# A change to a kernel

A Trainium2 kernel in raw Bass. Each change is traced through the code before it is run; then its result is given, and at the end why.

## The inputs

From the reference program:

~~~python
kernel_name = 'mk_vit_tower_cls_d2_tok_img768_r4_e0205b'
~~~

The reference program's inputs, by name, type and shape:

~~~text
x: float32 [16, 3, 128, 128]
cls_tok: float32 [1, 1, 192]
L0_tok_w_patch: float32 [768, 192]
L0_tok_b_patch: float32 [192]
L0_tok_g1: float32 [192]
L0_tok_beta1: float32 [192]
L0_tok_w_qkv: float32 [192, 2304]
L0_tok_w_out: float32 [768, 192]
L0_tok_b_out: float32 [192]
L0_tok_g2: float32 [192]
L0_tok_beta2: float32 [192]
L0_tok_w_ff1: float32 [192, 768]
L0_tok_b_ff1: float32 [768]
L0_tok_w_ff2: float32 [768, 192]
L0_tok_b_ff2: float32 [192]
L0_attn_W_attn: float32 [192, 576]
L0_attn_b_attn: float32 [576]
L0_ffn_gumbel_weights: float32 [3]
L0_ffn_n1l_g: float32 [192]
L0_ffn_n1l_b: float32 [192]
L0_ffn_n1s_g: float32 [192]
L0_ffn_n1s_b: float32 [192]
L0_ffn_w_qkv: float32 [192, 576]
L0_ffn_w_proj: float32 [192, 192]
L0_ffn_b_proj: float32 [192]
L0_ffn_n2l_g: float32 [192]
L0_ffn_n2l_b: float32 [192]
L0_ffn_n2s_g: float32 [192]
L0_ffn_n2s_b: float32 [192]
L0_ffn_w_fc1: float32 [192, 768]
L0_ffn_b_fc1: float32 [768]
L0_ffn_w_fc2: float32 [768, 192]
L0_ffn_b_fc2: float32 [192]
L1_attn_x_r: float32 [6, 192]
L1_attn_x_w: float32 [6, 192]
L1_attn_x_k: float32 [6, 192]
L1_attn_x_v: float32 [6, 192]
L1_attn_x_a: float32 [6, 192]
L1_attn_x_g: float32 [6, 192]
L1_attn_w0: float32 [6, 192]
L1_attn_w1: float32 [6, 192, 64]
L1_attn_w2: float32 [6, 64, 192]
L1_attn_a0: float32 [6, 192]
L1_attn_a1: float32 [6, 192, 64]
L1_attn_a2: float32 [6, 64, 192]
L1_attn_v0: float32 [6, 192]
L1_attn_v1: float32 [6, 192, 32]
L1_attn_v2: float32 [6, 32, 192]
L1_attn_g1: float32 [6, 192, 128]
L1_attn_g2: float32 [6, 128, 192]
L1_attn_k_k: float32 [6, 192]
L1_attn_k_a: float32 [6, 192]
L1_attn_r_k: float32 [6, 3, 64]
L1_attn_W_r: float32 [6, 192, 192]
L1_attn_W_k: float32 [6, 192, 192]
L1_attn_W_v: float32 [6, 192, 192]
L1_attn_W_o: float32 [6, 192, 192]
L1_attn_ln_x_w: float32 [6, 192]
L1_attn_ln_x_b: float32 [6, 192]
L1_attn_ln1_w: float32 [6, 192]
L1_attn_ln1_b: float32 [6, 192]
L1_attn_ln2_w: float32 [6, 192]
L1_attn_ln2_b: float32 [6, 192]
L1_attn_c_x_k: float32 [6, 192]
L1_attn_W_ck: float32 [6, 192, 768]
L1_attn_W_cv: float32 [6, 768, 192]
L1_ffn_router_w: float32 [16, 192]
L1_ffn_router_b: float32 [16]
L1_ffn_corr_bias: float32 [16]
L1_ffn_gWg: float32 [16, 192, 96]
L1_ffn_gbg: float32 [16, 96]
L1_ffn_gWu: float32 [16, 192, 96]
L1_ffn_gbu: float32 [16, 96]
L1_ffn_gWd: float32 [16, 96, 192]
L1_ffn_gbd: float32 [16, 192]
L1_ffn_sWg: float32 [192, 192]
L1_ffn_sbg: float32 [192]
L1_ffn_sWu: float32 [192, 192]
L1_ffn_sbu: float32 [192]
L1_ffn_sWd: float32 [192, 192]
L1_ffn_sbd: float32 [192]
~~~

## The kernel

This version passes the check below. Parts that the changes do not touch are left out, as marked.

~~~python
from contextlib import ExitStack
D = 192
B = 16
HALVES = 2
S = 2
NB = B // HALVES // S
NTOK = 64
T = NTOK + 1
CT = NB * NTOK
C = NB * T
NH = 12
LAYERS = 6
NEXP = 16
NI = 96
HID_TILES = NEXP * NI // 128
GROUP = 6
PADM = 256
MAX_SIGNALS = 147
def semaphores(pool, names):
    names = names.split()
    assert len(set(names)) == len(names) <= len(pool)
    return dict(zip(names, pool)), range(pool[0].num, pool[0].num + len(names))
# ... lines 23 to 25 left out
        last = pe.matmul(out, w[:, 1, 128 * m:128 * m + 128], x[:, 1], start=False, stop=True)
# ... lines 27 to 32 left out
def build(nc, dram, stop=99):
# ... lines 34 to 40 left out
    with outer:
        def sbuf(ctx, name, *shape):
            return ctx.enter_context(nc.sbuf_tensor(name, [128, *shape], F32))
        def field(buf, fields, name):
            at = 0
            for n, shape in fields:
# ... lines 47 to 49 left out
                if n == name:
                    part = buf[:, at:at + size]
                    if len(shape) == 2:
                        part = part.rearrange("p (a b) -> p a b", a=shape[0])
                    if len(shape) == 3:
                        part = part.rearrange("p (a b c) -> p a b c", a=shape[0], b=shape[1])
                    return part
# ... lines 57 to 62 left out
        consts = sbuf(outer, "consts", width(CONST_FIELDS))
# ... lines 64 to 86 left out
        def norm_scalar(act, sm, p, xc, sq, stat, rstd, e=0):
# ... lines 88 to 91 left out
            for s in range(S):
# ... lines 93 to 95 left out
                act.activation(rstd(s), rstd(s), ACT.Exp, scale=-0.5).then_inc(sm[p + "_rstd"], 1)
        def affine_scalar(act, sm, p, xn, out, gain, shift):
            for s in range(S):
                act.wait_ge(sm[p + "_scaled"], s + 1)
                for m in range(2):
                    last = act.activation(out(s)[:, m], xn(s)[:, m], ACT.Identity,
                                          scale=gain[:, m:m + 1], bias=shift[:, m:m + 1])
                last.then_inc(sm[p + "_affine"], 1)
        NORM = "mean squared var centred rstd log scaled affine"
        def norm_sems(*prefixes):
            return " ".join(f"{p}_{n}" for p in prefixes for n in NORM.split()) + " "
        with ExitStack() as ctx:
            sm, used = semaphores(pool, "consts_in cleared")
            with nc.Block() as block:
                @block.sync
                def _(sp):
                    sp.dma_start(consts[:, :], dram["consts"][:, :]).then_inc(sm["consts_in"], 16)
                    sp.wait_ge(sm["consts_in"], 16)
                @block.vector
                def _(dve):
# ... lines 116 to 118 left out
            nc.all_engine_barrier(sems_to_clear=used)
        halves = outer.enter_context(nc.Fori(0, HALVES))
        half = halves
        with ExitStack() as ctx:
            wt = sbuf(ctx, "tok_weights", width(TOK_FIELDS))
            def w(name):
                return field(wt, TOK_FIELDS, name)
# ... lines 126 to 128 left out
            patches = sbuf(ctx, "patches", 6, S * CT)
# ... lines 130 to 135 left out
            k = sbuf(ctx, "k", 6, S, CT)
            vt = sbuf(ctx, "vt", S * NB, 6, 64)
            gl = sbuf(ctx, "gl", 6, S, CT)
            probs = sbuf(ctx, "probs", 2, 6, 2, NTOK)
            probsT = sbuf(ctx, "probsT", 2, 6, 128)
# ... lines 141 to 147 stand in the diff
                                  "projected t_partial t_new ff1_made gelu_done ff2_made h_part h_out cls_in")
            def stat(s):
                return psum[:, 4 + s, 0:CT]
            def scores(p):
                return psum[:, 2 * (p % 2):2 * (p % 2) + 2, 0:6 * NTOK].rearrange("p e (h k) -> p e h k", h=6)
            def pv(i):
                return probs[:, i].rearrange("p g e k -> p e g k")
# ... lines 155 to 174 stand in the diff
                    for s in range(S):
                        pe.wait_ge(sm["n1_affine"], s + 1)
                        for g in range(6):
                            if s:
                                pe.wait_ge(sm["q_copied" if g < 3 else "k_copied"], g % 3 + 1)
# ... lines 180 to 229 left out
                    pe.wait_ge(sm["w_mlp"], 16)
# ... lines 231 to 256 left out
                def _(dve):
# ... lines 258 to 266 left out
                    def shift(p):
# ... lines 268 to 310 left out
                def _(act):
                    for s in range(S):
                        act.wait_ge(sm["embedded"], s + 1)
                        for m in range(2):
                            last = act.activation(t[:, m, s], psum[:, 2 * s + m, 0:CT], ACT.Identity, bias=v("b_patch")[:, m:m + 1])
                        last.then_inc(sm["t_ready"], 1)
# ... lines 317 to 322 left out
                    def exponent(p):
                        act.wait_ge(sm["shifted"], p + 1)
                        act.activation(probs[:, p % 2].rearrange("p g e k -> p (g e k)"), probs[:, p % 2].rearrange("p g e k -> p (g e k)"), ACT.Exp, scale=64 ** -0.5).then_inc(sm["exp_done"], 1)
# ... lines 326 to 345 left out
            nc.all_engine_barrier(sems_to_clear=used)
        with ExitStack() as ctx:
            wt = sbuf(ctx, "relu_weights", width(RELU_FIELDS))
# ... lines 349 to 359 left out
            sm, used = semaphores(pool, "w_in " + norm_sems("n1") + "qk_made q_copied k_copied v_made v_copied "
# ... lines 361 to 365 left out
            with nc.Block() as block:
                @block.sync
                def _(sp):
                    sp.dma_start(wt[:, :], dram["relu"][:, :]).then_inc(sm["w_in"], 16)
                @block.tensor
                def _(pe):
# ... lines 372 to 401 left out
                    def turn(n):
# ... lines 403 to 419 left out
                def _(dve):
# ... lines 421 to 450 left out
                def _(act):
# ... lines 452 to 462 left out
            nc.all_engine_barrier(sems_to_clear=used)
        KEEP = (192, 96, 64)
        with ExitStack() as ctx:
            wt = sbuf(ctx, "ffn_weights", width(FFN_FIELDS))
# ... lines 467 to 491 left out
            sm, used = semaphores(pool, "w_in " + norm_sems("n1", "n2", "n3") + "merging merged qk_made q_copied k_copied "
# ... lines 493 to 501 left out
            with nc.Block() as block:
                @block.sync
                def _(sp):
                    sp.dma_start(own[:, :], dram["ffn_own"][bass.ds(half, 1)].rearrange("a p n -> p (a n)")).then_inc(sm["w_in"], 16)
                    sp.dma_start(wt[:, :], dram["ffn"][:, :]).then_inc(sm["w_in"], 16)
                @block.gpsimd
                def _(gps):
# ... lines 509 to 521 left out
                    for i in (1, 2):
                        n = KEEP[i]
                        c = coef[0:n, i:i + 1]
                        for out, whole in ((w_proj[0:n, 0, 0:n], w("w_proj")[0:n, 0, 0:n]), (b_proj[0:n, 0:1], w("b_proj")[0:n, 0:1]),
                                           (b_fc2[0:n, 0:1], w("b_fc2")[0:n, 0:1])):
                            part = merge[0:n, 0:out.shape[1]]
# ... lines 528 to 532 left out
                def _(pe):
# ... lines 534 to 564 left out
                    def turn(n):
# ... lines 566 to 595 left out
                    for s in range(S):
                        pe.wait_ge(sm["n3_affine"], s + 1)
                        for x in range(len(HID) + 2):
                            if x < len(HID):
# ... lines 600 to 602 left out
                                w1 = w("w_fc1")[:, :, 128 * m:128 * m + 128]
# ... lines 604 to 619 left out
                def _(dve):
# ... lines 621 to 630 left out
                    def shift(n):
# ... lines 632 to 678 left out
                def _(act):
# ... lines 680 to 687 left out
                    def exponent(n):
                        act.wait_ge(sm["shifted"], n + 1)
                        act.activation(probs[0:T, n % 2], probs[0:T, n % 2], ACT.Exp, scale=16 ** -0.5).then_inc(sm["exp_done"], 1)
# ... lines 691 to 709 left out
                    for s in range(S):
                        for x, (i, m) in enumerate(HID):
# ... lines 712 to 715 left out
            nc.all_engine_barrier(sems_to_clear=used)
        with ExitStack() as rwkv:
# ... lines 718 to 720 left out
            early = sbuf(rwkv, "early_weights", width(EARLY_FIELDS))
            late = sbuf(rwkv, "late_weights", width(LATE_FIELDS))
# ... lines 723 to 727 left out
            r, k, v, kf, gate, thw, tha, thv, kk, kb = [sbuf(rwkv, n, 2, S, C) for n in
                ("r", "k_raw", "v", "k_final", "gate", "tanh_w", "tanh_a", "tanh_v", "kk", "kk_a")]
            low = sbuf(rwkv, "low_rank", 4, S, C)
            hid = sbuf(rwkv, "mix_hidden", 6, S, C)
            logw, grow, shrink = [hid[:, 2 * n:2 * n + 2] for n in range(3)]
            ar = sbuf(rwkv, "ar", 2, S, NB, 2, 64)
            rk, rkr, y, bonus = mixed[2], mixed[3], mixed[4], mixed[5]
            bk = sbuf(rwkv, "bk", 2, S, NB // 2, 4, 64)
            vp = sbuf(rwkv, "v_packed", 2, S, NB, 64)
            gram = sbuf(rwkv, "gram", S, 6, 2, 2, 64)
            X_, XT, W_ = [sbuf(rwkv, n, S, 6, 64) for n in ("inverse", "inverseT", "lower")]
            nv = sbuf(rwkv, "nv", S, 6, 64)
# ... lines 740 to 756 left out
            with ExitStack() as ctx:
                sm, used = semaphores(pool, norm_sems("n0"))
                with nc.Block() as block:
                    @block.gpsimd
                    def _(gps):
                        for part in (vf, xn, thw, tha, thv, low):
                            gps.memset(part[:], 0.0)
                    @block.tensor
                    def _(pe):
                        norm_tensor(pe, sm, "n0", stream(H), stream(sq), stat)
                    @block.vector
                    def _(dve):
                        norm_vector(dve, sm, "n0", stream(H), stream(xc), stat, lambda s: rstd[:, 0, s], stream(x))
                    @block.scalar
                    def _(act):
                        norm_scalar(act, sm, "n0", stream(xc), stream(sq), stat, lambda s: rstd[:, 0, s])
# ... lines 773 to 795 stand in the diff
                    return (earlier, s) in groups and groups.index((earlier, s)) < groups.index((group, s))
                names = ("n1_sums n1_steps n1_squared n1_root n1_affine n2_sums n2_steps n2_squared n2_root n2_affine mix_steps rkv_made "
                         "r_copied k_copied v_copied inner_made w1_tanh a1_copied v1_copied g1_tanh first_steps g1_ready outer_made outer_tanh "
                         "g2_copied decay_steps decays k_squared head_sums kk_floor kk_root kk_ready k_gain k_final rk_ready rkr_ready "
                         "v_steps v_packed y_own bonus a_ready b_ready gram_made gram_steps v_turned v_turned_copied xt_ready x_ready "
                         "w_made w_ready dx_made nv_made nv_copied u_made u_copied y_made y_ready gn_sums gn_steps gn_squared gn_root "
                         "bonus_shifted gate_steps o_made x_att mix2_steps hid_made rk_factors relu_done hid_ready out_made x_new").split()
                sm, used = semaphores(pool, "early_in late_in derived " + " ".join(f"{n}_{s}" for s in range(S) for n in names))
                def waits(engine):
                    def wait(name, s, n=1):
                        engine.wait_ge(sm[f"{name}_{s}"], n)
                    return wait
                def signal(name, s):
                    return sm[f"{name}_{s}"], 1
# ... lines 810 to 824 left out
                with nc.Block() as block:
                    @block.sync
                    def _(sp):
                        wait = waits(sp)
                        if late_row is not None:
                            if ("C", 1) in groups:
                                wait("x_new", 1)
                            sp.dma_start(late[:, :], dram["late"][bass.ds(late_row, 1)].rearrange("a p n -> p (a n)")).then_inc(sm["late_in"], 16)
                        if early_row is not None:
# ... lines 834 to 836 left out
                            sp.dma_start(early[:, :], dram["early"][bass.ds(early_row, 1)].rearrange("a p n -> p (a n)")).then_inc(sm["early_in"], 16)
                            sp.wait_ge(sm["early_in"], 16)
                        if late_row is not None:
                            sp.wait_ge(sm["late_in"], 16)
                    @block.gpsimd
                    def _(gps):
                        wait = waits(gps)
                        for step, s in steps:
                            if step == "A mean" and s == 0:
# ... lines 846 to 849 left out
                            elif step == "A v1":
# ... lines 851 to 859 left out
                            elif step == "D rkr":
# ... lines 861 to 865 left out
                            elif step == "D ab":
# ... lines 867 to 872 left out
                    def _(pe):
# ... lines 874 to 891 left out
                        def square(s, n, left, right, made):
                            for h, bp, j, b in units():
                                q0, u = 64 * j, 2 * h + bp
                                last = pe.matmul(psum[q0:q0 + 64, 4 * s + n, 64 * u:64 * u + 64], left(q0, u, j), right(q0, u, j),
                                                 start=True, stop=True)
                            last.then_inc(*signal(made, s))
                        for step, s in steps:
                            if step == "A mean":
                                if follows("A", "C", s):
                                    wait("x_new", s)
                                sums(s, x, bank(s, 2), "n1_sums")
                            elif step == "A var":
# ... lines 904 to 917 left out
                            elif step == "A w1":
                                wait("mix_steps", s, 9)
                                wait("k_copied", s)
                                inner(s, "w1", 3, 64, 2, "inner_made")
                            elif step == "A a1":
                                wait("mix_steps", s, 11)
                                inner(s, "a1", 4, 64, 3, "inner_made")
                            elif step == "A v1":
                                wait("v_copied", s)
                                inner(s, "v1", 2, 32, 0, "inner_made")
                            elif step == "A g1":
                                wait("mix_steps", s, 13)
                                inner(s, "g1", 5, 128, 1, "inner_made")
                            elif step == "A w2":
                                wait("w1_tanh", s)
                                wait("a1_copied", s)
                                widen(s, "w2", 0, 2, "outer_made")
                            elif step == "A a2":
                                wait("v1_copied", s)
                                wait("g1_tanh", s)
                                widen(s, "a2", 1, 0, "outer_made")
                            elif step == "A v2":
                                wait("outer_tanh", s)
                                widen(s, "v2", 2, 2, "outer_made")
                            elif step == "A g2":
                                wait("g1_ready", s)
                                wait("outer_tanh", s, 2)
                                widen(s, "g2", 3, 0, "outer_made")
                            elif step == "D kk":
                                if follows("D", "A", s):
# ... lines 948 to 950 left out
                            elif step == "D rk":
                                if follows("D", "A", s):
                                    wait("rk_ready", s)
                                    wait("g2_copied", s)
                                head_sums(s, "heads", rk, 0, "head_sums")
                            elif step == "D rkr":
                                wait("rkr_ready", s)
                                wait("kk_floor", s)
                                head_sums(s, "heads", rkr, 2, "head_sums")
                            elif step == "B turn":
                                wait("v_packed", s)
                                wait("bonus", s)
                                for bp in range(2):
                                    for m, rows in enumerate((128, 64)):
# ... lines 965 to 968 left out
                            elif step == "B gram":
# ... lines 970 to 978 left out
                            elif step == "B nv":
                                wait("gram_steps", s)
                                wait("v_turned_copied", s)
                                square(s, 3, lambda q0, n, j: gram[64 - q0:128 - q0, s, n, j, 0],
                                       lambda q0, n, j: uv[64 - q0:128 - q0, s, j, n], "nv_made")
                            elif step[:3] == "B w":
                                wait("x_ready", s, int(step[3]))
                                square(s, 0, lambda q0, n, j: gram[q0:q0 + 64, s, n, j, 0], lambda q0, n, j: X_[q0:q0 + 64, s, n], "w_made")
                            elif step[:3] == "B x":
                                lv = int(step[3])
                                wait("w_ready", s, lv)
                                wait("xt_ready", s, lv)
                                if lv < 5:
# ... lines 992 to 994 left out
                            elif step == "B u":
                                wait("nv_copied", s)
                                wait("xt_ready", s, 6)
                                square(s, 3, lambda q0, n, j: XT[q0:q0 + 64, s, n], lambda q0, n, j: nv[q0:q0 + 64, s, n], "u_made")
                            elif step == "B y":
                                wait("u_copied", s)
                                for h, bp, j, b in units():
# ... lines 1002 to 1023 stand in the diff
                                m = int(step[5])
                                if m == 0:
                                    wait("mix2_steps", s, 2)
                                if m >= 2:
                                    wait("relu_done", s, m - 1)
                                project(pe, [bank(s, 2 + m % 2)], wl("W_ck")[:, :, 128 * m:128 * m + 128], xx[:, :, s]).then_inc(*signal("hid_made", s))
                            elif step == "C out":
                                for i in range(6):
                                    wait("hid_ready", s, i + 1)
                                    for m in range(2):
                                        last = pe.matmul(bank(s, m), wl("W_cv")[:, i, 128 * m:128 * m + 128], hid[:, i, s],
# ... lines 1035 to 1037 left out
                    def _(dve):
                        wait = waits(dve)
                        for step, s in steps:
                            if step == "A mean":
                                wait("n1_sums", s)
                                dve.tensor_tensor(xc[:, :, s], x[:, :, s], spread(bank(s, 2), 1, 2), ALU.subtract).then_inc(*signal("n1_steps", s))
                            elif step == "A scale":
                                wait("n1_root", s, 2)
                                dve.tensor_tensor(xc[:, :, s], xc[:, :, s], spread(rstd[:, 0, s], 1, 2), ALU.mult).then_inc(*signal("n1_steps", s))
                            elif step == "A shift":
                                wait("n1_affine", s)
                                dve.tensor_tensor(by_batch(xx[:, :, s]), xn[:, :, s, :, 0:T], tokens(s), ALU.subtract).then_inc(*signal("mix_steps", s))
                            elif step == "A mix":
                                wait("mix_steps", s)
                                for i, name in enumerate(("x_r", "x_k", "x_v", "x_w", "x_a", "x_g")):
# ... lines 1053 to 1058 left out
                            elif step == "A a1":
                                wait("inner_made", s, 2)
                                dve.tensor_copy(low[0:64, 1, s], psum[0:64, 4 * s + 3, 0:C]).then_inc(*signal("a1_copied", s))
                            elif step == "A v1":
                                wait("inner_made", s, 3)
                                dve.tensor_copy(low[0:32, 2, s], psum[0:32, 4 * s, 0:C]).then_inc(*signal("v1_copied", s))
                            elif step == "A g1":
                                wait("g1_tanh", s)
                                dve.tensor_scalar(low[:, 3, s], low[:, 3, s], 0.5, 0.5, ALU.mult, ALU.add).then_inc(*signal("g1_ready", s))
                            elif step == "A w2":
# ... lines 1069 to 1074 left out
                            elif step == "A a2":
# ... lines 1076 to 1080 left out
                                dve.tensor_tensor(rk[:, :, s], r[:, :, s], kf[:, :, s], ALU.mult).then_inc(*signal("rk_ready", s))
                            elif step == "A g2":
                                wait("outer_made", s, 4)
                                dve.tensor_copy(gate[:, :, s], banks(s, 0)).then_inc(*signal("g2_copied", s))
                            elif step == "D kk":
                                wait("head_sums", s)
                                dve.tensor_scalar(rstd[:, :, s], banks(s, 2), 1e-24, None, ALU.max).then_inc(*signal("kk_floor", s))
                            elif step == "D rk":
                                if follows("D", "A", s):
# ... lines 1090 to 1097 left out
                            elif step == "D rkr":
                                wait("kk_root", s, 2)
                                for m in range(2):
                                    last = dve.scalar_tensor_tensor(kk[:, m, s], k[:, m, s], ve("k_k")[:, m:m + 1], rstd[:, m, s], ALU.mult, ALU.mult)
# ... lines 1102 to 1104 left out
                            elif step == "D ab":
                                wait("kk_ready", s)
                                wait("decays", s)
                                dve.scalar_tensor_tensor(kb[:, :, s], tha[:, :, s], 1.0, kk[:, :, s], ALU.add, ALU.mult).then_inc(*signal("a_ready", s))
                                for m in range(2):
                                    dve.tensor_tensor(ar[:, m, s, :, 0], by_batch(kk[:, :, s])[:, m, :, 1:T], by_batch(shrink[:, :, s])[:, m, :, 0:64], ALU.mult)
# ... lines 1111 to 1114 left out
                            elif step == "B gram":
                                wait("gram_made", s)
                                for h in range(3):
                                    last = dve.tensor_tensor(gram[:, s, 2 * h:2 * h + 2].rearrange("p b j a t -> p b (j a t)"),
                                                             psum[:, 4 * s + h, :].rearrange("p (b n) -> p b n", b=2), spread(const("gram"), 1, 2), ALU.mult)
                                last.then_inc(*signal("gram_steps", s))
                                wait("gram_steps", s)
                                for j in range(2):
                                    q = slice(64 * j, 64 * j + 64)
                                    last = dve.tensor_tensor(XT[q, s], gram[q, s, :, j, 0], spread(const("first")[q], 1, 6), ALU.mult)
# ... lines 1125 to 1129 left out
                            elif step[:3] == "B w":
                                lv = int(step[3])
                                wait("w_made", s, lv)
                                dve.tensor_tensor(W_[:, s], block_of(s, 0), spread(const("level")[:, lv], 1, 6), ALU.mult).then_inc(*signal("w_ready", s))
                            elif step[:3] == "B x":
                                lv = int(step[3])
                                wait("dx_made", s, lv)
                                if lv < 5:
                                    dve.tensor_tensor(X_[:, s], X_[:, s], block_of(s, 1), ALU.add).then_inc(*signal("x_ready", s))
                                    wait("x_ready", s, lv + 1)
                                    dve.transpose(XT[:, s], X_[:, s]).then_inc(*signal("xt_ready", s))
                                else:
                                    dve.tensor_tensor(XT[:, s], XT[:, s], block_of(s, 1), ALU.add).then_inc(*signal("xt_ready", s))
                            elif step == "B y":
# ... lines 1144 to 1175 stand in the diff
                                for m in range(2):
                                    part = by_batch(xx[:, :, s])[:, m]
                                    last = dve.scalar_tensor_tensor(part, part, vl("c_x_k")[:, m:m + 1], tokens(s)[:, m], ALU.mult, ALU.add)
                                last.then_inc(*signal("mix2_steps", s))
                            elif step == "C out":
# ... lines 1181 to 1183 left out
                    def _(act):
                        wait = waits(act)
                        def inverse_root(s, p, src, out, e):
# ... lines 1187 to 1189 left out
                            act.activation(out, out, ACT.Exp, scale=-0.5).then_inc(*signal(p + "_root", s))
# ... lines 1191 to 1193 left out
                        def affine(s, p, gain, shift):
                            wait(p + "_steps", s, 2)
                            for m in range(2):
                                last = act.activation(tokens(s)[:, m], by_batch(xc[:, :, s])[:, m], ACT.Identity,
                                                      scale=gain[:, m:m + 1], bias=shift[:, m:m + 1])
                            last.then_inc(*signal(p + "_affine", s))
                        def half_tanh(s, i, n, out):
                            wait("outer_made", s, i + 1)
                            for m in range(2):
                                last = act.activation(out[:, m, s], bank(s, n + m), ACT.Tanh, scale=0.5, bias=derived[:, i, m:m + 1])
                            last.then_inc(*signal("outer_tanh", s))
                        act.preload_act_table_set("natural_log_exp_and_others")
                        for step, s in steps:
                            if step == "A mean":
                                squared(s, "n1")
                            elif step == "A var":
                                inverse_root(s, "n1", bank(s, 2), rstd[:, 0, s], 0)
                            elif step == "A scale":
# ... lines 1212 to 1221 left out
                            elif step == "A w1":
                                wait("inner_made", s)
                                act.activation(low[0:64, 0, s], psum[0:64, 4 * s + 2, 0:C], ACT.Tanh).then_inc(*signal("w1_tanh", s))
                            elif step == "A g1":
                                wait("inner_made", s, 4)
                                act.activation(low[:, 3, s], bank(s, 1), ACT.Tanh, scale=0.5).then_inc(*signal("g1_tanh", s))
                            elif step == "A w2":
# ... lines 1229 to 1231 left out
                            elif step == "A a2":
                                half_tanh(s, 1, 0, tha)
                                wait("outer_tanh", s, 2)
                                for m in range(2):
                                    last = act.activation(kf[:, m, s], tha[:, m, s], ACT.Identity, scale=derived[:, 3, m:m + 1], bias=derived[:, 4, m:m + 1])
                                last.then_inc(*signal("k_gain", s))
                                wait("k_copied", s)
                                for m in range(2):
                                    last = act.activation(temp[:, m, s], k[:, m, s], ACT.Square, scale=ve("k_k")[:, m:m + 1])
                                last.then_inc(*signal("k_squared", s))
                            elif step == "A v2":
                                half_tanh(s, 2, 2, thv)
                                act.preload_act_table_set("natural_log_exp_and_others")
                            elif step == "D kk":
                                if follows("D", "A", s):
                                    wait("rk_ready", s)
                                for m in range(2):
                                    last = act.activation(rkr[:, m, s], rk[:, m, s], ACT.Identity, scale=ve("r_k")[:, m:m + 1])
                                last.then_inc(*signal("rkr_ready", s))
                                wait("kk_floor", s)
                                act.activation(rstd[:, :, s], rstd[:, :, s], ACT.Ln, scale=2.0 ** 20).then_inc(*signal("kk_root", s))
                                wait("kk_root", s)
                                act.activation(rstd[:, :, s], rstd[:, :, s], ACT.Exp, scale=-0.5, bias=eps[:, 2:3]).then_inc(*signal("kk_root", s))
                            elif step == "D rk":
                                if follows("D", "A", s):
                                    wait("decay_steps", s, 2)
                                act.activation(shrink[:, :, s], logw[:, :, s], ACT.Exp)
                                act.activation(grow[:, :, s], logw[:, :, s], ACT.Exp, scale=-1.0).then_inc(*signal("decays", s))
                            elif step == "B turn":
                                wait("v_turned", s)
                                for j in range(2):
                                    q = slice(64 - 64 * j, 128 - 64 * j)
# ... lines 1264 to 1266 left out
                            elif step == "B nv":
                                wait("nv_made", s)
                                act.activation(nv[:, s].rearrange("p n t -> p (n t)"), psum[:, 4 * s + 3, 0:384], ACT.Copy).then_inc(*signal("nv_copied", s))
                            elif step == "B u":
                                wait("u_made", s)
                                for j in range(2):
# ... lines 1273 to 1294 stand in the diff
                                wait("hid_made", s, m + 1)
                                act.activation(hid[:, m, s], bank(s, 2 + m % 2), ACT.Relu).then_inc(*signal("relu_done", s))
                                wait("relu_done", s, m + 1)
                                act.activation(hid[:, m, s], hid[:, m, s], ACT.Square).then_inc(*signal("hid_ready", s))
                nc.all_engine_barrier(sems_to_clear=used)
# ... lines 1300 to 1304 left out
            rwkv_block([(step, 1) for step in C_STEPS], None, None)
            with ExitStack() as ctx:
                sm, used = semaphores(pool, "h_new")
                with nc.Block() as block:
                    @block.vector
                    def _(dve):
                        dve.tensor_tensor(H[:, :, :, :], H[:, :, :, :], x[:, :, :, :], ALU.add).then_inc(sm["h_new"], 1)
                nc.all_engine_barrier(sems_to_clear=used)
        with ExitStack() as moe:
            xn = sbuf(moe, "moe_xn", 2, S, C)
            cT = sbuf(moe, "weights_of_experts", S, C)
            experts = sbuf(moe, "experts", GROUP, width(EXPERT_FIELDS))
            with ExitStack() as ctx:
                wt = sbuf(ctx, "moe_weights", width(MOE_FIELDS))
# ... lines 1319 to 1329 left out
                sm, used = semaphores(pool, "w_in experts_in " + norm_sems("n1") + "logits steps tanh_done chosen c_turned c_copied "
                                      "gate_made up_made silu_done hidden_ready out_made h_new")
                def w(name):
                    return field(wt, MOE_FIELDS, name)
                def stat(s):
                    return psum[:, 6 + s, 0:C]
                with nc.Block() as block:
                    @block.sync
                    def _(sp):
                        sp.dma_start(wt[:, :], dram["moe"][:, :]).then_inc(sm["w_in"], 16)
                        for e in range(GROUP):
                            sp.dma_start(experts[:, e], dram["experts"][e]).then_inc(sm["experts_in"], 16)
                        sp.wait_ge(sm["experts_in"], 16 * GROUP)
                    @block.tensor
                    def _(pe):
# ... lines 1345 to 1356 left out
                        for s in range(S):
                            if s == 0:
                                pe.wait_ge(sm["steps"], 1)
# ... lines 1360 to 1366 left out
                        for s in range(S):
                            pe.wait_ge(sm["hidden_ready"], s + 1)
                            pe.wait_ge(sm["c_copied"], S)
                            for m in range(2):
                                out = psum[:, 4 * s + m, 0:C]
                                c = slice(128 * m, 128 * m + 128)
# ... lines 1373 to 1377 left out
                    def _(dve):
                        norm_vector(dve, sm, "n1", stream(H), stream(xn), stat, lambda s: rstd[:, s], stream(xn))
                        at = [0]
                        def link(ins):
                            at[0] += 1
                            ins.then_inc(sm["steps"], 1)
                            dve.wait_ge(sm["steps"], at[0])
                        P_ = slice(0, T)
# ... lines 1386 to 1433 left out
                    def _(act):
                        norm_scalar(act, sm, "n1", stream(xn), stream(sq), stat, lambda s: rstd[:, s])
                        act.preload_act_table_set("silu_and_others")
                        act.wait_ge(sm["steps"], 1)
                        act.activation(score[0:T], score[0:T], ACT.Tanh, scale=0.5).then_inc(sm["tanh_done"], 1)
# ... lines 1439 to 1447 left out
                nc.all_engine_barrier(sems_to_clear=used)
            with nc.Fori(0, HID_TILES // GROUP) as turn, ExitStack() as ctx:
# ... lines 1450 to 1452 left out
                sm, used = semaphores(pool, "next_in gate_made up_made silu_done up_gated c_spread hidden_ready down_made h_new")
                def w(e, name):
                    return field(experts[:, e], EXPERT_FIELDS, name)
                with nc.Block() as block:
                    @block.sync
                    def _(sp):
                        for e in range(GROUP):
                            sp.wait_ge(sm["down_made"], S * (e + 1))
                            sp.dma_start(experts[:, e], dram["experts"][bass.ds(turn * GROUP + (GROUP + e), 1)].rearrange("a p n -> p (a n)")
                                         ).then_inc(sm["next_in"], 16)
                        sp.wait_ge(sm["next_in"], 16 * GROUP)
                    @block.tensor
                    def _(pe):
# ... lines 1466 to 1487 left out
                    def _(dve):
# ... lines 1489 to 1506 left out
                    def _(act):
# ... lines 1508 to 1514 left out
                nc.all_engine_barrier(sems_to_clear=used)
        with ExitStack() as ctx:
            sm, used = semaphores(pool, "stored")
            with nc.Block() as block:
                @block.sync
                def _(sp):
                    sp.dma_start(dram["out"][bass.ds(half, 1)].rearrange("a p n -> p (a n)"),
                                 H[:, :, :, :].rearrange("p a b c -> p (a b c)")).then_inc(sm["stored"], 16)
                    sp.wait_ge(sm["stored"], 16)
            nc.all_engine_barrier(sems_to_clear=used)
# ... lines 1525 to 1527 left out
TOK_VECS = ["b_patch", "g1", "beta1", "b_out", "g2", "beta2", "b_ff2"]
TOK_FIELDS = [("w_patch", (6, PADM)), ("vec", (2, len(TOK_VECS))), ("b_ff1", (6,)),
# ... lines 1530 to 1537 left out
MOE_FIELDS = [("router", (2, NEXP)), ("router_b", (NEXP,)), ("corr", (NEXP,)), ("sWg", (2, PADM)), ("sWu", (2, PADM)),
# ... lines 1539 to 1541 left out
def width(fields):
    total = 0
    for _, shape in fields:
        size = 1
        for k in shape:
            size *= k
        total += size
    return total
# ... lines 1550 to 1575 left out
def constants():
# ... lines 1577 to 1582 left out
    gram = np.block([[own, other], [other, own]])
# ... lines 1584 to 1595 left out
def kernel(**inputs):
# ... lines 1597 to 1603 left out
    tok = {n: i["L0_tok_" + n] for n in ("w_patch", "b_ff1", "w_qkv", "w_out", "w_ff1", "w_ff2", *TOK_VECS)}
# ... lines 1605 to 1615 left out
    dram = {n: nc.dram_tensor(n + "_dram", a.shape, mybir.dt.float32, kind="ExternalInput").ap() for n, a in arrays.items()}
    dram["out"] = nc.dram_tensor("out_dram", (HALVES, 128, 2 * S * C), mybir.dt.float32, kind="ExternalOutput").ap()
# ... lines 1618 to 1622 left out
RELU_FIELDS = [("w_qk", (2, 768)), ("b_qk", (6,)), ("w_v", (2, D)), ("b_v", (D,))]
FFN_FIELDS = [("w_qk", (2, 768)), ("w_v", (2, D)), ("w_proj", (2, PADM)), ("b_proj", (2,)), ("w_fc1", (2, 768)),
# ... lines 1625 to 1630 left out
def more_arrays(i):
# ... lines 1632 to 1668 left out
    gate, up, down = side(g["gWg"]), side(g["gWu"]), g["gWd"].reshape(NEXP * NI, D)
# ... lines 1670 to 1676 left out
~~~

## The check

Each version is built for the chip and then run in the instruction-level simulator with its race detector on. The run must end, and the outputs must be finite and agree with the reference within bounds. A version can fail by a data race, a semaphore race, a deadlock, NaN or inf, wrong values, a read of memory that it has not written, or a refusal by the build. The simulator fills memory that was never written with NaN and refuses most reads of bytes that still belong to an earlier tile. The race detector takes semaphore waits and drains, with what follows from them, as order. Queue order serves between TensorE's matmuls and transposes, except in the row-tile case below; on another engine it does not order a compute instruction's write after an earlier compute instruction's read, whatever the distance. It also counts as data races, when nothing orders them, two engines on one PSUM bank and 32-partition quadrant, reads included; two matmuls from different row tiles of one tiling mode into one bank and quadrant; and two Pool instructions in which different Q7 cores both read or both write the same 16 partitions, the cores being counted from each operand's start partition. A wait on an engine's compute instruction covers its earlier compute instructions. Most reads of SBUF or PSUM bytes last written under another tensor's name are refused, padding included.

## Change 1, to the kernel above

~~~diff
--- before.py
+++ after.py
@@ -141,7 +141,7 @@
             small = sbuf(ctx, "tok_small", 2, 3, 2, 6)
             o = q
             PAIRS = S * NB // 2
-            sm, used = semaphores(pool, "w_embed w_attn w_mlp embedded t_ready "
+            sm, used = semaphores(pool, "embed0_in embed1_in embed2_in w_attn w_mlp embedded t_ready "
                                   + norm_sems("n1", "n2") +
                                   "qk_made q_copied k_copied v_made v_copied scores_made max_found shifted "
                                   "exp_done summed inverted normed transposed probsT_copied o_made o_copied "
@@ -155,20 +155,25 @@
             with nc.Block() as block:
                 @block.sync
                 def _(sp):
-                    sp.dma_start(patches[:, :, :], dram["patches"][bass.ds(half, 1)].rearrange("a p k n -> p (a k) n")).then_inc(sm["w_embed"], 16)
-                    cut = [0, width(TOK_FIELDS[:3]), width(TOK_FIELDS[:5]), width(TOK_FIELDS)]
-                    for i, n in enumerate(["w_embed", "w_attn", "w_mlp"]):
+                    for j in range(0, 6, 2):
+                        sp.dma_start(patches[:, j:j + 2], dram["patches"][bass.ds(half, 1), :, j:j + 2].rearrange("a p k n -> p (a k) n")).then_inc(sm[f"embed{j // 2}_in"], 16)
+                        c = slice(PADM * j, PADM * (j + 2) if j < 4 else width(TOK_FIELDS[:3]))
+                        sp.dma_start(wt[:, c], dram["tok"][:, c]).then_inc(sm[f"embed{j // 2}_in"], 16)
+                    cut = [width(TOK_FIELDS[:3]), width(TOK_FIELDS[:5]), width(TOK_FIELDS)]
+                    for i, n in enumerate(["w_attn", "w_mlp"]):
                         sp.dma_start(wt[:, cut[i]:cut[i + 1]], dram["tok"][:, cut[i]:cut[i + 1]]).then_inc(sm[n], 16)
                     sp.dma_start(small[:, 0, 0, 0, 0:2], dram["cls"][:, :]).then_inc(sm["cls_in"], 16)
                 @block.tensor
                 def _(pe):
-                    pe.wait_ge(sm["w_embed"], 32)
-                    for s in range(S):
-                        for m in range(2):
-                            for j in range(6):
+                    for j in range(6):
+                        if j % 2 == 0:
+                            pe.wait_ge(sm[f"embed{j // 2}_in"], 32)
+                        for s in range(S):
+                            for m in range(2):
                                 last = pe.matmul(psum[:, 2 * s + m, 0:CT], w("w_patch")[:, j, 128 * m:128 * m + 128],
                                                  patches[:, j, CT * s:CT * s + CT], start=(j == 0), stop=(j == 5))
-                        last.then_inc(sm["embedded"], 1)
+                            if j == 5:
+                                last.then_inc(sm["embedded"], 1)
                     pe.wait_ge(sm["t_ready"], S)
                     norm_tensor(pe, sm, "n1", stream(t), stream(sq), stat)
                     pe.wait_ge(sm["w_attn"], 16)
@@ -773,23 +778,18 @@
                 nc.all_engine_barrier(sems_to_clear=used)
             A_STEPS = ["A mean", "A var", "A scale", "A shift", "A mix", "A r", "A k", "A v", "A w1", "A a1", "A v1", "A g1",
                        "A w2", "A a2", "A v2", "A g2"]
-            B_STEPS = ["B turn", "B gram", "B nv", *(f"B {part}{lv}" for lv in range(1, 6) for part in "wx"), "B u", "B y"]
-            C_STEPS = ["C mean", "C var", "C scale", "C gate", "C o", "C n mean", "C n var", "C n scale", "C n shift",
-                       *(f"C hid{m}" for m in range(6)), "C out"]
-            D_STEPS = ["D kk", "D rk", "D rkr", "D ab"]
-            THEN_D = ["C mean", "C var", "C scale", "C gate"]
-            THEN_B = ["C o", "C n mean", "C n var", "C n scale", "C n shift", "C hid2", "C out",
-                      "A mean", "A var", "A scale", "A shift", "A mix", "A v", "A g1", "A g2"]
+            C_STEPS = ["G mean", "G var", "G scale", "G gate", "G o", "C mean", "C var", "C scale", "C shift", *(f"C hid{m}" for m in range(6)), "C out"]
+            DB_STEPS = ["D kk", "D rk", "D rkr", "D ab",
+                         "B turn", "B gram", "B nv", *(f"B {part}{lv}" for lv in range(1, 6) for part in "wx"), "B u", "B y"]
+            BESIDE = {"C hid0":0,"C hid1":0,"C hid3":0,"C hid4":0,"C hid5":0,"A r":0,"A k":0,"A w1":0,"A a1":0,"A v1":0,"A w2":0,"A a2":0,"A v2":0}
             def phase(b, other, with_c, with_a=True):
-                d, bs = [(step, b) for step in D_STEPS], [(step, b) for step in B_STEPS]
-                steps = [] if with_c else [d.pop(0) for _ in D_STEPS]
+                left = [(step, b) for step in DB_STEPS]
+                steps = []
                 for step in (C_STEPS if with_c else []) + (A_STEPS if with_a else []):
                     steps.append((step, other))
-                    if step in THEN_D:
-                        steps.append(d.pop(0))
-                    if step in THEN_B:
-                        steps.append(bs.pop(0))
-                return steps + bs
+                    n = BESIDE.get(step, 1)
+                    steps, left = steps + left[:n], left[n:]
+                return steps + left
             def rwkv_block(steps, early_row, late_row):
                 groups = [(step[0], s) for step, s in steps]
                 def follows(group, earlier, s):
@@ -1002,22 +1002,22 @@
                                     n, r0, c = 2 * h + bp, head_rows(h), 256 * (h // 2) + 64 * b
                                     last = pe.matmul(psum[r0:r0 + 64, 4 * s, c:c + 64], uv[:, s, j, n], gram[:, s, n, j, 1], start=True, stop=True)
                                 last.then_inc(*signal("y_made", s))
-                            elif step == "C mean":
-                                if follows("C", "B", s):
+                            elif step == "G mean":
+                                if follows("G", "B", s):
                                     wait("y_ready", s)
                                 head_sums(s, "headavg", y, 2, "gn_sums")
-                            elif step == "C var":
+                            elif step == "G var":
                                 wait("gn_squared", s)
                                 head_sums(s, "headavg", sq, 2, "gn_sums")
-                            elif step == "C o":
+                            elif step == "G o":
                                 if s == 0:
                                     pe.wait_ge(sm["late_in"], 16)
                                 wait("gate_steps", s, 2)
                                 whole(s, wl("W_o"), y, 0, "o_made")
-                            elif step == "C n mean":
+                            elif step == "C mean":
                                 wait("x_att", s)
                                 sums(s, x, bank(s, 2), "n2_sums")
-                            elif step == "C n var":
+                            elif step == "C var":
                                 wait("n2_squared", s)
                                 sums(s, sq, bank(s, 2), "n2_sums")
                             elif step[:5] == "C hid":
@@ -1144,32 +1144,32 @@
                                 wait("y_made", s)
                                 part = by_batch(y[:, :, s])[..., 1:T]
                                 dve.tensor_tensor(part, part, psum[:, 4 * s, :].rearrange("p (m b t) -> p m b t", m=2, b=NB), ALU.add).then_inc(*signal("y_ready", s))
-                            elif step == "C mean":
+                            elif step == "G mean":
                                 wait("gn_sums", s)
                                 dve.tensor_tensor(xc[:, :, s], y[:, :, s], banks(s, 2), ALU.subtract).then_inc(*signal("gn_steps", s))
-                            elif step == "C scale":
+                            elif step == "G scale":
                                 wait("gn_root", s, 2)
                                 if s == 0:
                                     dve.wait_ge(sm["late_in"], 16)
                                 for m in range(2):
                                     last = dve.scalar_tensor_tensor(xc[:, m, s], xc[:, m, s], vl("ln_x_w")[:, m:m + 1], rstd[:, m, s], ALU.mult, ALU.mult)
                                 last.then_inc(*signal("gn_steps", s))
-                            elif step == "C gate":
+                            elif step == "G gate":
                                 wait("gn_steps", s, 2)
                                 wait("bonus_shifted", s)
                                 dve.tensor_tensor(xc[:, :, s], xc[:, :, s], bonus[:, :, s], ALU.add).then_inc(*signal("gate_steps", s))
                                 wait("gate_steps", s)
                                 dve.tensor_tensor(y[:, :, s], xc[:, :, s], gate[:, :, s], ALU.mult).then_inc(*signal("gate_steps", s))
-                            elif step == "C o":
+                            elif step == "G o":
                                 wait("o_made", s)
                                 dve.tensor_tensor(x[:, :, s], x[:, :, s], banks(s, 0), ALU.add).then_inc(*signal("x_att", s))
-                            elif step == "C n mean":
+                            elif step == "C mean":
                                 wait("n2_sums", s)
                                 dve.tensor_tensor(xc[:, :, s], x[:, :, s], spread(bank(s, 2), 1, 2), ALU.subtract).then_inc(*signal("n2_steps", s))
-                            elif step == "C n scale":
+                            elif step == "C scale":
                                 wait("n2_root", s, 2)
                                 dve.tensor_tensor(xc[:, :, s], xc[:, :, s], spread(rstd[:, 0, s], 1, 2), ALU.mult).then_inc(*signal("n2_steps", s))
-                            elif step == "C n shift":
+                            elif step == "C shift":
                                 wait("n2_affine", s)
                                 dve.tensor_tensor(by_batch(xx[:, :, s]), xn[:, :, s, :, 0:T], tokens(s), ALU.subtract).then_inc(*signal("mix2_steps", s))
                                 wait("mix2_steps", s)
@@ -1273,22 +1273,22 @@
                                     q = slice(64 * j, 64 * j + 64)
                                     last = act.activation(uv[q, s, j].rearrange("p n c -> p (n c)"), psum[q, 4 * s + 3, 0:384], ACT.Copy)
                                 last.then_inc(*signal("u_copied", s))
-                            elif step == "C mean":
+                            elif step == "G mean":
                                 squared(s, "gn")
-                            elif step == "C var":
+                            elif step == "G var":
                                 inverse_root(s, "gn", banks(s, 2), rstd[:, :, s], 1)
                                 if s == 0:
                                     act.wait_ge(sm["late_in"], 16)
-                                if follows("C", "D", s):
+                                if follows("G", "D", s):
                                     wait("bonus", s)
                                 for m in range(2):
                                     last = act.activation(bonus[:, m, s], bonus[:, m, s], ACT.Identity, bias=vl("ln_x_b")[:, m:m + 1])
                                 last.then_inc(*signal("bonus_shifted", s))
-                            elif step == "C n mean":
+                            elif step == "C mean":
                                 squared(s, "n2")
-                            elif step == "C n var":
+                            elif step == "C var":
                                 inverse_root(s, "n2", bank(s, 2), rstd[:, 0, s], 0)
-                            elif step == "C n scale":
+                            elif step == "C scale":
                                 affine(s, "n2", vl("ln2_w"), vl("ln2_b"))
                             elif step[:5] == "C hid":
                                 m = int(step[5])
~~~

### Trace

1. The hunks, in diff order.
   - Token block semaphores: `w_embed` goes; `embed0_in embed1_in embed2_in` come.
   - Sync: one patches DMA and one weights DMA become three pairs, each pair on its own semaphore. `cut` loses its first piece.
   - TensorE: the patch matmul loop changes from s, m, j to j, s, m, over PSUM banks 0 to 3.
   - Step lists: the first five C steps become "G ...", and "C n ..." becomes "C ...". D and B merge into `DB_STEPS`, and `BESIDE` replaces `THEN_D`/`THEN_B`.
   - PE, DVE and ACT branches: renamed to match. `follows("C","B")` and `follows("C","D")` become `follows("G",...)`.

2. Semaphore names. The token block had 5 + 16 + 8 + 8 + 9 = 46 names and now has 48. `MAX_SIGNALS = 147` leaves room. `used` is built from the name list, so the closing barrier clears the new ones. All names are distinct.

3. Do the weight pieces cover what the old one did? `TOK_FIELDS[:3]` is w_patch 6*256 = 1536, vec 2*7 = 14 and b_ff1 6, which makes 1556.
   - j=0 gives columns 0 to 512, j=2 gives 512 to 1024, and j=4 gives 1024 to 1556.
   - The next cut starts at 1556. There is no gap and no overlap.
   - `patches[:, j:j + 2]` takes k 0-1, 2-3 and 4-5 of six, each 2 x 512 floats per partition.
   - The DRAM side is [1, 128, 2, 512] rearranged to p (a k) n with a = 1. The old operand merged the same size-1 dimension with k=6. Shapes match, both sides are F32, and the DMA touches only DRAM and SBUF.

4. Can a wait of 32 pass early? Each `embedN_in` receives exactly two DMAs of 16, so 32 needs both complete. The Trainium skill's DMA page says only the full count means that the data has landed. Before the change three DMAs fed separate counts in the same manner. Matmul j=0,1 reads w_patch columns 0 to 512 and patches 0-1 after `embed0_in`. j=2,3 follow `embed1_in` and j=4,5 follow `embed2_in`. Every read is covered.

5. Does interleaving four accumulation groups break them? The banks are 2*s+m = 0, 1, 2, 3, one group each. At j=0 each gets `start=True`. The PSUM page says a first matmul clears only its own bank's bits over the written quadrants, so no group clears another. j=1 to 4 accumulate and j=5 stops. The groups share no bank.

6. `embedded` counts. At j=5, s=0, after m=1, `last` (bank 1) increments to 1; at s=1, after bank 3, to 2. ACT waits `s + 1` and reads banks 0,1 while PE writes 2,3. The TensorE page says that MATMULs complete in program order, so bank 0 is done too. No shared bank is in use by both engines.

7. Who else needed `w_embed`? ACT reads `v("b_patch")`, which lies in columns 1536 to 1550, in the third pair. ACT's `embedded` wait follows PE's `embed2_in` wait, so the read is ordered. Other uses of `w_embed` would sit in left-out lines; none is printed.

8. The schedule with C. Steps whose BESIDE value is the default 1 are: G mean, var, scale, gate, o (5); C mean, var, scale, shift, hid2, out (6); A mean, var, scale, shift, mix, v, g1, g2 (8). That is 19. `DB_STEPS` is 4 + 3 + 10 + 2 = 19. The old order gave D at the first four and B at the other fifteen in the same places. The sequence is identical apart from names, and with no A steps the remainder is appended as before.

9. The schedule without C differs. Old: D kk, D rk, D rkr, D ab, then A mean, B turn, and so on. New: A mean, D kk, A var, D rk, A scale, D rkr, A shift, D ab, A mix, B turn, A r, A k, A v, B gram, ..., A g1, B nv, ..., A g2, B w1, then x1 to B y in a row. Five points follow.

10. Can this deadlock? PE, DVE, ACT and Pool walk one `steps` list. A(other) keeps its own order, and so does D,B(b). Printed waits name signals of the same stream s from the same or an earlier step: PE "D rkr" waits `kk_floor` from DVE "D kk", and PE "B turn" waits `v_packed` and `bonus`, which D steps must give. No printed wait points forward in the list, so each queue head can progress.

11. Can A(1) race with D(0)? Buffers are indexed by s: `rstd[:, :, s]`, `temp[:, m, s]`, `kk[:, :, s]`, `hid[:, i, s]` (also logw, grow, shrink), `low[.., s]`, `xc[:, :, s]`. PSUM banks are 4*s + n, so D(0) uses 0 to 3 and A(1) uses 4 to 7. Streams share only weights and constants, which both read. The call rows at lines 1300 to 1304 and the early-weight waits at 834 to 836 are left out. D reads `ve("k_k")`, and A(1) of that phase reads the same early weights as D.

12. Pool order: "A v1"(1) came after "D rkr"(0) and "D ab"(0) before, and still does, since D ab now sits at A shift. "A mean" on Pool acts only for s == 0, and here A is on s = 1. The Q7 core sequence is unchanged.

13. ACT tables: D kk and D rk use Ln and Exp and now fall after A mean and A var. Both precede the tanh of A w1, under the preload of `natural_log_exp_and_others` at the start.

14. B run together: w1, x1, w2, ... carry waits such as `w_ready` at lv and `xt_ready` at lv. Old levels 4 and 5 already ran with nothing between them, so the waits themselves hold the order.

15. Renames and `follows`. Groups are keyed by step[0], so "G" is its own group.
   - `follows("G","B",s)` compares the first G with the first B of one stream. The old C group began at the same step, so the answer is equal.
   - `follows("A","C",s)` still finds C before A and waits `x_new`.
   - `("C", 1) in groups` stays true wherever C_STEPS for stream 1 are present, the lone tail block included.
   - In PE, "G mean/var/o" and "C mean/var" are each handled. DVE has G mean, scale, gate, o and C mean, scale, shift. ACT has G mean, var and C mean, var, scale. `step[:5] == "C hid"` clashes with none.
   - `late_in` waits moved with the G branches.

16. Weighing. No fault appears. The riskiest new accesses are the early matmuls on partly loaded weights, closed by `pe.wait_ge(sm[f"embed{j // 2}_in"], 32)`, and D(0) mixed into A(1), closed by the per-stream buffers and banks. The residual doubt is in left-out lines. The forecast is a pass.

Verdict before the run: it passes the check (chance of passing: 90 in 100).

### Result

The version passed the check.

## Why change 1 passed

A near version failed with a semaphore race:

~~~text
SemaphoreRace: PE (I-128) waits for semaphore $100 signal0 >= 32, which can be met by SP (I-108) (incremented it to 16), SP (I-109) (incremented it to 32) and also by SP (I-120) (incremented it to 80), SP (I-121) (incremented it to 96): on hardware the wait may pass after either.
~~~

From that version to this one:

~~~diff
--- before.py
+++ after.py
@@ -142,5 +142,5 @@
             o = q
             PAIRS = S * NB // 2
-            sm, used = semaphores(pool, "w_embed w_attn w_mlp embedded t_ready "
+            sm, used = semaphores(pool, "embed0_in embed1_in embed2_in w_attn w_mlp embedded t_ready "
                                   + norm_sems("n1", "n2") +
                                   "qk_made q_copied k_copied v_made v_copied scores_made max_found shifted "
@@ -157,7 +157,7 @@
                 def _(sp):
                     for j in range(0, 6, 2):
-                        sp.dma_start(patches[:, j:j + 2], dram["patches"][bass.ds(half, 1), :, j:j + 2].rearrange("a p k n -> p (a k) n")).then_inc(sm["w_embed"], 16)
+                        sp.dma_start(patches[:, j:j + 2], dram["patches"][bass.ds(half, 1), :, j:j + 2].rearrange("a p k n -> p (a k) n")).then_inc(sm[f"embed{j // 2}_in"], 16)
                         c = slice(PADM * j, PADM * (j + 2) if j < 4 else width(TOK_FIELDS[:3]))
-                        sp.dma_start(wt[:, c], dram["tok"][:, c]).then_inc(sm["w_embed"], 16)
+                        sp.dma_start(wt[:, c], dram["tok"][:, c]).then_inc(sm[f"embed{j // 2}_in"], 16)
                     cut = [width(TOK_FIELDS[:3]), width(TOK_FIELDS[:5]), width(TOK_FIELDS)]
                     for i, n in enumerate(["w_attn", "w_mlp"]):
@@ -168,5 +168,5 @@
                     for j in range(6):
                         if j % 2 == 0:
-                            pe.wait_ge(sm["w_embed"], 16 * (j + 2))
+                            pe.wait_ge(sm[f"embed{j // 2}_in"], 32)
                         for s in range(S):
                             for m in range(2):
~~~

The place most likely to break is the split embed load: six DMAs in three pairs, each pair gating two values of `j` on TensorE. `.then_inc(sm[f"embed{j // 2}_in"], 16)` gives each semaphore exactly two increments, so `pe.wait_ge(sm[f"embed{j // 2}_in"], 32)` is met only when both DMAs of its own pair have landed.

The near version put all six on `w_embed` and waited for `16 * (j + 2)`. Its message says that PE (I-128), waiting for 32, can be met by I-108 and I-109 (to 16 and 32) but also by I-120 and I-121 (to 80 and 96). The latter two are likely the last pair, given the totals. The deciding rule comes from the message and from the Trainium skill's DMA page: DMAs in flight together on one semaphore can fill each other's count, since nothing orders their completion. Only the full sum, 96, would identify them all.

The four interleaved accumulation groups are safe because bank `2 * s + m` holds one group, and `first_mm` clears only its own bank. In the schedule, C phases keep the old order, with 19 paired slots for 19 D and B steps. Phases without C interleave D with A, and the run passed.

The trace in hindsight. The forecast was right. Step 4 decided it: two DMAs of 16 per semaphore, so 32 needs both.

Step 4 is false where it says "Before the change three DMAs fed separate counts": two DMAs fed `w_embed`, awaited at 32, and one each fed `w_attn` and `w_mlp`.

Steps 7, 11 and 12 rest partly on left-out lines: other uses of `w_embed`, the phase calls, and the claim that "here A is on s = 1". The pass settles these for the checker. A chip run was not run.

To carry over. When one load is split into DMAs that are waited for in stages, check that every partial wait equals the total of all increments its semaphore can receive, leaving out those ordered after the wait or after the increments that it counts; while its DMAs are unordered, a shared semaphore with rising thresholds identifies no piece before the full sum.
